# Two transformer layers: memory attention, then softmax attention, with gated feed-forward

A Trainium2 kernel in Tile, and a series of changes to it. Each change is traced through the code, then its result is given.

The kernel keeps eight `[128, 512]` row tiles in `xs` and updates them through memory attention, a feed-forward block, softmax attention and a second feed-forward block. In the first part `queries` builds the query features, `turn_memory` turns the memory matrices into `m`, and `fold` multiplies each head of `m` by its summed output weights into `mw`, whose column `LAST` holds `z` so that `read` gets the denominators from the same matmul. Sixteen block DMAs first place `m_in` in the first two heads of `mw`, viewed as `squares`, and the vector engine transposes the 32 by 32 blocks into `m`. PSUM tiles rotate through eight slots of tag `mm`, and weights rotate through pools such as `wop` (six slots) and `wffn` (one slot per tag). The framework derives waits from each tile's reads and writes, `tc.issue_after` adds edges on one engine, and `tc.manual_schedule` keeps the Pool engine in code order.

## The inputs

The reference program's inputs, by name, type and shape:

~~~text
L0_attn_hidden_states: float32 [2, 512, 512]
L0_attn_Wq: float32 [4096, 512]
L0_attn_bq: float32 [4096]
L0_attn_Wk: float32 [1024, 512]
L0_attn_bk: float32 [1024]
L0_attn_Wv: float32 [1024, 512]
L0_attn_bv: float32 [1024]
L0_attn_Wo: float32 [512, 4096]
L0_attn_M: float32 [8, 128, 128]
L0_attn_z: float32 [8, 128]
L0_ffn_w_gate: float32 [1376, 512]
L0_ffn_w_up: float32 [1376, 512]
L0_ffn_w_down: float32 [512, 1376]
L1_attn_Wqkv: float32 [512, 384]
L1_attn_bqkv: float32 [384]
L1_attn_Wo: float32 [128, 512]
L1_attn_bo: float32 [512]
L1_ffn_w_gate: float32 [1376, 512]
L1_ffn_w_up: float32 [1376, 512]
L1_ffn_w_down: float32 [512, 1376]
~~~

## The kernel

This version passes the check below. Parts that the changes do not touch are left out, as marked.

~~~python
import math
from contextlib import ExitStack
import concourse.bass as bass
import concourse.tile as tile
from concourse import mybir
from concourse.bass import ts
from concourse.masks import make_identity
from concourse._compat import with_exitstack
F32 = mybir.dt.float32
F32R = mybir.dt.float32r
I32, I16, I8 = mybir.dt.int32, mybir.dt.int16, mybir.dt.int8
PE = mybir.EngineType.PE
AF = mybir.ActivationFunctionType
ALU = mybir.AluOpType
AX = mybir.AxisListType
PSUM = bass.MemoryType.PSUM
P = 128
B, S, HID = 2, 512, 512
NT = S // P
NK = HID // P
NH, G, D = 8, 4, 128
INTER = 1376
CHUNKS = [(i, min(P, INTER - i)) for i in range(0, INTER, P)]
GROUPS = [4, 4, 3]
LN_EPS = 1e-5
DEN_EPS = 1e-6
LAST = HID - 1
SQ = 32
LENT = 3
TOP12 = -4096
BELOW_HALF = 0.5 - 2.0**-13
@with_exitstack
def kernel_body(
    ctx: ExitStack,
    tc: tile.TileContext,
    x_in: bass.AP,
    wq_in: bass.AP,
    bq_in: bass.AP,
    wo0_in: bass.AP,
    m_in: bass.AP,
    z_in: bass.AP,
    gu0_in: bass.AP,
    wd0_in: bass.AP,
# ... lines 44 to 51 left out
):
    nc = tc.nc
    ctx.enter_context(tc.manual_schedule(engines={mybir.EngineType.Pool}))
    const = ctx.enter_context(tc.tile_pool(name="const", bufs=1))
    wffn = ctx.enter_context(tc.tile_pool(name="wffn", bufs=1))
    xp = ctx.enter_context(tc.tile_pool(name="xp", bufs=8))
    xtp = ctx.enter_context(tc.tile_pool(name="xtp", bufs=2))
    small = ctx.enter_context(tc.tile_pool(name="small", bufs=4))
    ps = ctx.enter_context(tc.tile_pool(name="ps", bufs=8, space=PSUM))
    ident = const.tile([P, P], F32, tag="ident", name="ident")
    ones = const.tile([P, P], F32, tag="ones", name="ones")
    wqkv = const.tile([P, NK, 3 * D], F32, tag="wqkv", name="wqkv")
    bv = const.tile([P, D], F32, tag="bv", name="bv")
    wo1 = const.tile([D, HID], F32, tag="wo1", name="wo1")
    bo = const.tile([P, HID], F32, tag="bo", name="bo")
    fill = const.tile([P, 16], F32, tag="fill", name="fill")
    nc.gpsimd.memset(fill[0:1, 0:1], 0.0)
    def psum(name):
        return ps.tile([P, 512], F32, tag="mm", name=name)
    xs = [[], []]
    def load_x(b, tiles=range(NT)):
        for t in tiles:
            x = xp.tile([P, HID], F32, tag="x", name=f"x_{b}_{t}")
            eng = nc.scalar if b == 0 and t == 1 else nc.sync
            eng.dma_start(x, x_in[b, ts(t, P), :])
            xs[b].append(x)
    load_x(0, range(2))
    bq = const.tile([D, NH], F32, tag="bq", name="bq")
    z = const.tile([D, NH], F32, tag="z", name="z")
    nc.vector.memset(ones, 1.0)
    make_identity(nc, ident)
    ln_eps = const.tile([P, 1], F32, tag="ln_eps", name="ln_eps")
    nc.vector.memset(ln_eps, LN_EPS)
    minus_half = const.tile([P, 1], F32, tag="minus_half", name="minus_half")
    nc.vector.memset(minus_half, -0.5)
    den_eps = const.tile([P, 1], F32, tag="den_eps", name="den_eps")
    nc.vector.memset(den_eps, DEN_EPS)
    below_half = const.tile([P, 1], F32, tag="below_half", name="below_half")
    nc.vector.memset(below_half, -BELOW_HALF)
    rise = psum("rise")
    for _ in range(8):
        nc.tensor.matmul(rise[:, :P], ones, ones, start=True, stop=True)
    copies = []
    def transposed(rows, name, in_turn=False):
        xt = xtp.tile([P, NK, S], F32, tag="xt", name=f"xt_{name}")
        done = None
        for k in range(NK):
            pt = psum(f"pt_{name}_{k}")
            with ExitStack() as tied:
                if in_turn and k:
                    tied.enter_context(tc.issue_after(done.ins))
                for t in range(NT):
                    done = nc.tensor.transpose(pt[:, ts(t, P)], rows[t][:, ts(k, P)], ident)
            move = nc.vector.tensor_copy if k == 1 or k % 2 > in_turn else nc.scalar.copy
            copies.append(move(xt[:, k, :], pt))
        return xt
    taken = {}
    def layernorm_stats(row, name):
        st = small.tile([P, 6], F32, tag="st", name=f"st_{name}")
        taken[name] = nc.vector.bn_stats(st, row)
        mv = small.tile([P, 2], F32, tag="mv", name=f"mv_{name}", bufs=8)
        nc.vector.bn_aggr(mv, st)
        return root(mv, name)
    def root(mv, name):
        rstd = small.tile([P, 1], F32, tag="rstd", name=f"rstd_{name}", bufs=8)
        nc.gpsimd.tensor_tensor(rstd, mv[:, 1:2], ln_eps, ALU.add)
        nc.gpsimd.tensor_tensor(rstd, rstd, minus_half, ALU.pow)
        return mv, rstd
    def layernorm_apply(out, row, stats):
        mv, rstd = stats
        nc.vector.tensor_scalar(
            out, row, mv[:, 0:1], rstd, ALU.subtract, ALU.mult
        )
    def cut_to_12(y):
        yi = y.bitcast(I32)
        nc.vector.tensor_single_scalar(yi, yi, TOP12, ALU.bitwise_and)
    def truncated_parts(pool, y, n, name):
        a = pool.tile([P, S], I8, tag="tr_a", name=f"ta_{name}")
        b = pool.tile([P, S], I16, tag="tr_b", name=f"tb_{name}")
        nc.scalar.activation(a[:n], y, AF.Relu, bias=below_half[:n])
        nc.scalar.activation(b[:n], y, AF.Relu, bias=below_half[:n], scale=-1.0)
        return a, b
    def largest(blocks, name):
        k = len(blocks)
        mx = small.tile([P, k], F32, tag=f"mx{k}", name=f"mx_{name}", bufs=1)
        for i, w in enumerate(blocks):
            nc.vector.reduce_max(mx[:, i : i + 1], w, AX.X)
        return mx
    def over_partitions(mx, name):
        k = mx.shape[-1]
        pm = psum(f"pmx_{name}")
        nc.tensor.transpose(pm[:k, :P], mx, ident)
        top = small.tile([k, 1], F32, tag=f"top{k}", name=f"top_{name}", bufs=1)
        nc.vector.reduce_max(top, pm[:k, :P], AX.X)
        dg = small.tile([k, k], F32, tag=f"dg{k}", name=f"dg_{name}", bufs=1)
        nc.vector.tensor_scalar_mul(dg, ident[:k, :k], top)
        return dg
    def scales(dg, name):
        k = dg.shape[-1]
        pb = psum(f"pbc_{name}")
        nc.tensor.matmul(pb[:, :k], ones[:k, :], dg, start=True, stop=True)
        sc = const.tile([P, k], F32, tag=f"sc_{name}", name=f"sc_{name}")
        nc.vector.tensor_scalar(sc, pb[:, :k], 1e-30, 3e38, ALU.max, ALU.min)
        inv = const.tile([P, k], F32, tag=f"inv_{name}", name=f"inv_{name}")
        nc.vector.reciprocal(inv, sc)
        return sc, inv
    def compare(junk, t, w, sc, count):
        nc.vector.scalar_tensor_tensor(
            junk, t, sc, w, ALU.mult, ALU.not_equal, accum_out=count
        )
    def total(counts, name):
        tot = small.tile([P, 1], F32, tag="tot", name=f"tot_{name}", bufs=1)
        nc.vector.reduce_sum(tot, counts, AX.X)
        return tot
    def verdict(tot, sc, name):
        k = sc.shape[-1]
        pf = psum(f"pf_{name}")
        nc.tensor.matmul(pf[:, :1], ones, tot, start=True, stop=True)
        yes = small.tile([P, 1], F32, tag="yes", name=f"yes_{name}", bufs=1)
        nc.vector.tensor_scalar(yes, pf[:, :1], 0.0, None, ALU.is_equal)
        no = small.tile([P, 1], F32, tag="no", name=f"no_{name}", bufs=1)
        nc.vector.tensor_scalar(no, pf[:, :1], 0.0, None, ALU.not_equal)
        flag = const.tile([1, 1], I32, tag=f"flag_{name}", name=f"flag_{name}")
        nc.vector.tensor_copy(flag, yes[0:1, 0:1])
        eff = const.tile([P, k], F32, tag=f"eff_{name}", name=f"eff_{name}")
        nc.vector.tensor_scalar(eff, sc, yes, no, ALU.mult, ALU.add)
        return flag, eff
    def branch(flag):
        return nc.values_load(flag[0:1, 0:1], engines=[PE], min_val=0, max_val=1)
    def up_weights(gu_in, name, chunks=range(len(CHUNKS))):
        gus = []
        for c in chunks:
            i, n = CHUNKS[c]
            gu = wffn.tile([P, 2, NK, n], F32, tag=f"gu{c}", name=f"gu{name}_{c}")
            at = 2 * HID * i
            nc.sync.dma_start(
                gu.rearrange("p a k i -> p (a k i)"),
                gu_in[at : at + 2 * HID * n].rearrange("(p f) -> p f", p=P),
            )
            gus.append(gu)
        return gus
    def down_weights(wd_in, name):
        wds = []
        for c, (i, n) in enumerate(CHUNKS):
            wd = wdp.tile([P, HID], F32, tag=f"wd{c}", name=f"wd{name}_{c}")
            nc.sync.dma_start(wd[:n], wd_in[i : i + n, :])
            if n < P:
                nc.gpsimd.memset(wd[n:], 0.0)
            wds.append(wd)
        return wds
    def split(b):
        hi = xtp.tile([P, NK, S], F32, tag="xt", name=f"xh_{b}").bitcast(F32R)
        los = [pair_tile(f"xl_{b}_{i}").bitcast(F32R) for i in range(2)]
        his = [hi[:, k, :] for k in range(NK)]
        los = [los[k // 2][:, k % 2, :] for k in range(NK)]
        def block(k):
            pt = psum(f"pt_f0{b}_{k}")
            for t in range(NT):
                nc.tensor.transpose(pt[:, ts(t, P)], xs[b][t][:, ts(k, P)], ident)
            nc.scalar.copy(his[k], pt)
            nc.vector.tensor_sub(los[k], pt, his[k].bitcast(F32))
        return his + los, block
    wop = ctx.enter_context(tc.tile_pool(name="wop", bufs=6))
    def pair_tile(name):
        return wop.tile([P, 2, HID], F32, tag="wo", name=name)
    wqp = ctx.enter_context(tc.tile_pool(name="wqp", bufs=4))
    def query_tile(name):
        return wqp.tile([P, 2, HID], F32, tag="wq", name=name)
    with tc.tile_pool(name="a0w", bufs=1) as a0w, tc.tile_pool(name="a0", bufs=2) as a0:
        wq = []
        for h in range(NH):
            if h % 2 == 0:
                two = query_tile(f"wq{h}").rearrange("p a (k d) -> p a k d", k=NK)
            w = two[:, h % 2]
            nc.sync.dma_start(w, wq_in[h])
            wq.append(w)
            if h == 0:
                load_x(0, range(2, NT))
            elif h == 1:
                nc.sync.dma_start(bq, bq_in)
                nc.sync.dma_start(z, z_in)
        load_x(1)
        m = a0w.tile([D, NH, D], F32, tag="m", name="m")
        wos = []
        for h in range(NH):
            halves = []
            if h == 6:
                gus = up_weights(gu0_in, "0", range(1))
            for j in range(2):
                w = pair_tile(f"wo{h}_{j}")
                nc.sync.dma_start(w, wo0_in[h, :, ts(j, G // 2), :])
                halves.append(w)
            wos.append(halves)
        gus += up_weights(gu0_in, "0", range(1, len(CHUNKS)))
        nc.sync.dma_start(wqkv, wqkv_in.rearrange("(k p) f -> p k f", p=P))
        bqk = const.tile([D, 3], F32, tag="bqk", name="bqk")
        nc.sync.dma_start(bqk, bqk_in)
        nc.sync.dma_start(bv, bv_in.to_broadcast([P, D]))
        nc.sync.dma_start(wo1, wo1_in)
        nc.sync.dma_start(bo, bo_in.to_broadcast([P, HID]))
        mw = a0w.tile([D, NH, HID], F32, tag="mw", name="mw")
        squares = mw[:, :2, :].rearrange("d a (b e) -> d (a b) e", e=D)
        nc.gpsimd.tensor_copy(mw[:, 2, :NH], z)
        for i in range(D // SQ):
            for j in range(D // SQ):
                nc.gpsimd.dma_start(squares[ts(i, SQ), :, ts(j, SQ)], m_in[ts(j, SQ), :, ts(i, SQ)])
        def query_products(pq, xt, h, at):
            for k in range(NK):
                done = nc.tensor.matmul(
                    pq[:, at], wq[h][:, k, :], xt[:, k, at],
                    start=(k == 0), stop=(k == NK - 1),
                )
            return done
        def first_rows(xt, t):
            pt = psum(f"pt_a00_{t}")
            for k in range(NK):
                done = nc.tensor.transpose(pt[:, ts(k, P)], xs[0][t][:, ts(k, P)], ident)
            pt = pt.rearrange("p (k t) -> p k t", k=NK)
            nc.scalar.copy(xt[:, :2, ts(t, P)], pt[:, :2])
            nc.vector.tensor_copy(xt[:, 2:, ts(t, P)], pt[:, 2:])
            return done
        def first_queries(pq, xt):
            done = first_rows(xt, 0)
            for t in range(NT):
                if t + 1 < NT:
                    with tc.issue_after(done.ins):
                        done = first_rows(xt, t + 1)
                with tc.issue_after(done.ins):
                    done = query_products(pq, xt, 0, ts(t, P))
            return done
        elus = []
        def queries(b, xt, h):
            pq = psum(f"pq_{b}_{h}")
            if b == h == 0:
                done = first_queries(pq, xt)
            else:
                done = query_products(pq, xt, h, slice(0, S))
            e = a0.tile([D, S], F32, tag="e", name=f"e_{b}_{h}")
            nc.scalar.activation(e, pq, AF.Exp, bias=bq[:, h : h + 1])
            r = a0.tile([D, S], F32, tag="r", name=f"r_{b}_{h}")
            nc.scalar.activation(r, pq, AF.Relu, bias=bq[:, h : h + 1])
            q = a0.tile([D, S], F32, tag="q", name=f"q_{b}_{h}", bufs=16)
            elus.append(nc.vector.scalar_tensor_tensor(q, e, 1.0, r, ALU.min, ALU.add))
            qs[b].append(q)
            return done
        def turn_memory():
            for i in range(2):
                nc.vector.transpose(
                    m[:, 4 * i : 4 * i + 4, :].rearrange("d h e -> d (h e)"), mw[:, i, :]
                )
        def sum_weights(eng, h):
            w, w1 = wos[h]
            eng.tensor_add(w, w, w1)
            s = a0.tile([D, HID], F32, tag="wos", name=f"wos{h}", bufs=4)
            eng.tensor_add(s, w[:, 0, :], w[:, 1, :])
            wos[h] = s
        def fold(h):
            p = psum(f"pmw_{h}")
            nc.tensor.matmul(p, m[:, h, :], wos[h], start=True, stop=True)
            c = small.tile([P, 1], F32, tag="col", name=f"col_{h}", bufs=2)
            nc.scalar.mul(c, p[:, LAST:], -1.0)
            nc.scalar.activation(mw[:, h, :LAST], p[:, :LAST], AF.Identity, bias=c)
        def read(b, t, between):
            x = xs[b][t]
            ys, steps = [], []
            for h0 in range(0, NH, 4):
                four = []
                den = small.tile([P, 4], F32, tag="den", name=f"den_{b}_{t}_{h0}")
                for j in range(4):
                    po = psum(f"po0_{b}_{t}_{h0 + j}")
                    nc.tensor.matmul(
                        po, qs[b][h0 + j][:, ts(t, P)], mw[:, h0 + j, :],
                        start=True, stop=True,
                    )
                    nc.scalar.activation(
                        den[:, j : j + 1], po[:, LAST:], AF.Identity, bias=den_eps
                    )
                    four.append(po)
                nc.vector.reciprocal(den, den)
                for j in range(4):
                    d = den[:, j : j + 1]
                    if h0 + j < LENT:
                        y = a0.tile([P, HID], F32, tag="y", name=f"y_{b}_{t}_{j}", bufs=3)
                        nc.scalar.activation(
                            y[:, :LAST], four[j][:, :LAST], AF.Copy, scale=d
                        )
                        if ys:
                            nc.gpsimd.tensor_add(
                                ys[0][:, :LAST], ys[0][:, :LAST], y[:, :LAST]
                            )
                        ys.append(y)
                    else:
                        steps.append(nc.vector.scalar_tensor_tensor(
                            x[:, :LAST], four[j][:, :LAST], d, x[:, :LAST], ALU.mult, ALU.add
                        ))
            between(steps)
            nc.gpsimd.tensor_add(x[:, :LAST], x[:, :LAST], ys[0][:, :LAST])
            return steps
        def ternary(eng, out, w, factor):
            if eng is nc.scalar:
                eng.activation(out, w, AF.Copy, scale=factor)
            else:
                eng.tensor_scalar(out, w, factor, None, ALU.mult)
        counts = const.tile([P, 2 * len(CHUNKS)], F32, tag="counts", name="counts")
        def check_up(c, a):
            n = CHUNKS[c][1]
            w = gus[c][:, a].rearrange("p k i -> p (k i)")
            t = a0.tile([P, NK * P], F32R, tag="t", name=f"t_{c}_{a}")
            ternary(nc.scalar, t[:, : NK * n], w, inv_up[:, a : a + 1])
            junk = a0.tile([P, NK * P], I8, tag="junk", name=f"junk_{c}_{a}", bufs=1)
            i = 2 * c + a
            compare(
                junk[:, : NK * n], t[:, : NK * n].bitcast(F32), w,
                sc_up[:, a : a + 1], counts[:, i : i + 1],
            )
        checks = [(c, a) for c in range(len(CHUNKS)) for a in range(2)]
        qs = [[], []]
        xt = xtp.tile([P, NK, S], F32, tag="xt", name="xt_a00")
        with tc.issue_after(queries(0, xt, 0).ins):
            queries(0, xt, 1)
        for h in range(2, NH):
            queries(0, xt, h)
            if h == 4:
                sum_weights(nc.gpsimd, 0)
                sum_weights(nc.vector, 1)
            elif h == 6:
                xt1 = transposed(xs[1], "a01")
                sum_weights(nc.vector, 2)
                with tc.issue_after(elus[5].ins):
                    turn_memory()
        sum_weights(nc.gpsimd, 3)
        for h in range(NH):
            queries(1, xt1, h)
            if h == 0:
                nc.gpsimd.tensor_copy(mw[:, :, LAST], z)
                sum_weights(nc.vector, 4)
                sum_weights(nc.gpsimd, 5)
                fold(0)
                fold(1)
                with tc.issue_after(elus[6].ins):
                    mx_up = largest(
                        [gus[0][:, a].rearrange("p k i -> p (k i)") for a in range(2)], "up"
                    )
            elif h == 1:
                top_up = over_partitions(mx_up, "up")
            elif h == 2:
                sc_up, inv_up = scales(top_up, "up")
                fold(2)
                fold(3)
                sum_weights(nc.vector, 6)
                sum_weights(nc.gpsimd, 7)
            elif h == 3:
                fold(4)
            elif h == 5:
                fold(5)
                fold(6)
            elif h == 6:
                fold(7)
# ... lines 410 to 413 left out
        def norm_a0(i, steps):
            b, t = order[i]
            with tc.issue_after(steps[1].ins):
                stats = layernorm_stats(xs[b][t], f"a0{b}_{t}")
            with tc.issue_after(steps[-1].ins):
                mv, rstd = stats
                off = small.tile([P, 1], F32, tag="off", name=f"off_{i}")
                nc.vector.tensor_scalar(off, mv[:, 0:1], rstd, -1.0, ALU.mult, ALU.mult)
            nc.scalar.activation(xs[b][t], xs[b][t], AF.Identity, bias=off, scale=rstd)
        def divided(c, a):
            n = CHUNKS[c][1]
            if c not in ts_up:
                t = query_tile(f"tu_{c}").bitcast(F32R)
                ts_up[c] = t.rearrange("p a (k i) -> p a k i", k=NK)
                if n < P:
                    nc.gpsimd.memset(ts_up[c][:, :, :, n:].bitcast(F32), 0.0)
            ternary(nc.scalar, ts_up[c][:, a, :, :n], gus[c][:, a], inv_up[:, a : a + 1])
        ts_up, x2 = {}, []
        for i, (b, t) in enumerate(order):
# ... lines 433 to 435 left out
            if i == 3:
                tot_up = total(counts, "up")
            elif i == 4:
                flag_up, eff_up = verdict(tot_up, sc_up, "up")
            if i in (3, 4, 5):
                for a in range(2):
# ... lines 442 to 449 left out
    fp = ctx.enter_context(tc.tile_pool(name="fp", bufs=2))
    def inter_tiles(name, dtype=F32):
        return [
            [
                fp.tile([P, n, S], dtype, tag=f"it{b}{g}", name=f"it_{name}{b}{g}", bufs=1)
                for g, n in enumerate(GROUPS)
            ]
            for b in range(B)
        ]
    wdp = ctx.enter_context(tc.tile_pool(name="wdp", bufs=1))
    wds = down_weights(wd0_in, "0")
    with tc.tile_pool(name="f0", bufs=2) as f0:
        ternary_up = branch(flag_up)
        silu_scale = const.tile([P, 1], F32, tag="silu_scale", name="silu_scale")
# ... lines 464 to 466 left out
        for b in range(B):
            nc.gpsimd.memset(its[b][2][CHUNKS[-1][1] :, 2, :].bitcast(F32), 0.0)
        def up(b, c, behind=()):
            n = CHUNKS[c][1]
            t = ts_up[c]
            pp = [psum(f"pg_f0{b}_{c}"), psum(f"pu_f0{b}_{c}")]
            with tc.If(ternary_up > 0) as way:
                for a in range(2):
                    for i in range(2 * NK):
                        nc.tensor.matmul(
                            pp[a], t[:, a, i % NK, :], x2[b][i],
                            start=(i == 0), stop=(i == 2 * NK - 1),
                        )
            with way.Else():
                for a in range(2):
                    for i in range(2 * NK):
                        nc.tensor.matmul(
                            pp[a][:n], gus[c][:, a, i % NK, :],
                            x2[b][i].bitcast(F32),
                            start=(i == 0), stop=(i == 2 * NK - 1),
                        )
            sg = fp.tile([P, S], F32, tag="sg", name=f"sg_f0{b}_{c}")
            with ExitStack() as tied:
                for step in behind:
                    tied.enter_context(tc.issue_after(step.ins))
                nc.scalar.activation(sg[:n], pp[0][:n], AF.Silu, scale=silu_scale[:n])
            y = f0.tile([P, S], F32, tag="y", name=f"y_f0{b}_{c}")
# ... lines 494 to 499 left out
            nc.vector.scalar_tensor_tensor(
                it[:n], tb[:n], 128.0, ta[:n], ALU.min, ALU.subtract
            )
            inter[b].append(it)
# ... lines 504 to 509 left out
        counts_d = const.tile([P, len(CHUNKS)], F32, tag="counts_d", name="counts_d")
        nc.gpsimd.memset(counts_d, 0.0)
        td = []
        def check_down(c):
            if c % 2 == 0:
                pair = wffn.tile([P, 2, NK, P], F32, tag=f"gu{c // 2}", name=f"td_{c}")
                td.extend(pair[:, a].rearrange("p k i -> p (k i)") for a in range(2))
            ternary(nc.gpsimd, td[c].bitcast(F32R), wds[c], inv_d)
            junk = f0.tile([P, HID], I8, tag="tr_a", name=f"junk_d{c}")
            compare(junk, td[c], wds[c], sc_d, counts_d[:, c : c + 1])
        def down(b, t):
            pd = psum(f"pd_f0{b}_{t}")
            last = len(CHUNKS) - 1
            with tc.If(ternary_d > 0) as way:
                for c in range(len(CHUNKS)):
                    nc.tensor.matmul(
                        pd, inter[b][c][:, ts(t, P)], td[c].bitcast(F32R),
                        start=(c == 0), stop=(c == last),
                    )
            with way.Else():
                for c in range(len(CHUNKS)):
                    nc.tensor.matmul(
                        pd, inter[b][c][:, ts(t, P)].bitcast(F32), wds[c],
                        start=(c == 0), stop=(c == last),
                    )
            return pd
        pds, ys, stats, moved = {}, {}, {}, {}
        def scaled(i):
            y = f0.tile([P, HID], F32, tag="y", name=f"yd_{i}")
            moved[i] = nc.scalar.activation(y, pds[i], AF.Copy, scale=down_scale)
            cut_to_12(y)
            ys[i] = y
        def added(i, behind=(), late=()):
            b, t = order[i]
            with ExitStack() as tied:
                for step in behind:
                    tied.enter_context(tc.issue_after(step.ins))
                ta, tb = truncated_parts(f0, ys[i], P, f"d{i}")
            x = xs[b][t]
            nc.vector.scalar_tensor_tensor(x, tb, 128.0, x, ALU.min, ALU.subtract)
            with ExitStack() as tied:
                for step in late:
                    tied.enter_context(tc.issue_after(step.ins))
                taken[i] = nc.vector.scalar_tensor_tensor(x, x, -1.0, ta, ALU.mult, ALU.add)
            stats[i] = layernorm_stats(x, f"f0_{i}")
        def f0_down(i):
            if i < len(order):
                pds[i] = down(*order[i])
                scaled(i)
            if 0 <= i - 1 < len(order):
                added(i - 1)
            if 0 <= i - 2 < len(order):
                normed(i - 2)
        def normed(i):
            b, t = order[i]
            n = min(i + 1, len(order) - 1)
            with tc.issue_after(taken[n if t == NT - 1 else f"f0_{n}"].ins):
                layernorm_apply(xs[b][t], xs[b][t], stats[i])
        to_divide[2:2] = [None, None]
        for c in range(3):
            up(0, c)
        parts, block = split(1)
        x2.append(parts)
        for k in range(NK):
            block(k)
        step = up(0, 3)
        with tc.issue_after(step.ins):
            mx_d = largest([wds[0]], "down")
        for c in range(3):
            up(1, c)
        top_d = over_partitions(mx_d, "down")
        for c in range(4, 8):
            up(0, c)
            if c == 4:
                sc_d, inv_d = scales(top_d, "down")
            up(1, c - 1)
            for i in range(2 * c - 8, 2 * c - 6):
                check_down(i)
        up(0, 8)
        up(1, 7)
        check_down(8)
        check_down(9)
        up(0, 9)
        check_down(10)
        up(0, 10)
        tot_d = total(counts_d, "down")
        up(1, 8)
        flag_d, eff_d = verdict(tot_d, sc_d, "down")
        down_scale = const.tile([P, 1], F32, tag="down_scale", name="down_scale")
        nc.vector.tensor_scalar(down_scale, eff_d, -128.0, None, ALU.mult)
        up(1, 9)
        ternary_d = branch(flag_d)
        for i in range(2):
            f0_down(i)
        up(1, 10, moved.values())
        for i in range(2, len(order) - 2):
            f0_down(i)
# ... lines 607 to 616 left out
    def joined_weights(gu_in, c):
        i, n = CHUNKS[c]
        own = wffn.tile([P, 2 * NK * n], F32, tag=f"gu{c}", name=f"gu1_{c}")
        full, half = own[:, : NK * P], own[:, NK * P :]
        gate, up = (
            gu_in[2 * HID * i : 2 * HID * (i + n)]
            .rearrange("(p a k i) -> a p k i", p=P, a=2, k=NK)[a]
            for a in range(2)
        )
        first = full.rearrange("p (k i) -> p k i", k=NK)
        nc.sync.dma_start(first[:, :, :n], gate)
        nc.sync.dma_start(first[:, :, n:], up[:, :, P // 2 :])
        nc.sync.dma_start(half.rearrange("p (k i) -> p k i", k=NK), up[:, :, : P // 2])
        return full, half
    gus = up_weights(gu1_in, "1", range(6, len(CHUNKS) - 1))
    gus.append(joined_weights(gu1_in, len(CHUNKS) - 1))
    wds = down_weights(wd1_in, "1")
    gus = up_weights(gu1_in, "1", range(6)) + gus
    BIG = 4096.0
    MAIN, CROSS = 1.0 + 1.0 / BIG, 1.0 / BIG
    UPPER = 1.0 - 2.0**-13
    cutp = ctx.enter_context(tc.tile_pool(name="cutp", bufs=2))
    def upper(h, src):
        return nc.scalar.activation(h, src, AF.Copy, scale=UPPER)
    def weight_upper(w, h, name):
        upper(h, w)
        big = cutp.tile([P, 512], F32, tag="big", name=f"big_{name}")
        nc.scalar.activation(big, w, AF.Copy, scale=BIG)
        return big
    def weight_parts(w, parts, name, big=None):
        h, l, d = parts
        if big is None:
            big = weight_upper(w, h, name)
        nc.vector.scalar_tensor_tensor(l, h.bitcast(F32), -BIG, big, ALU.mult, ALU.add)
        return nc.vector.tensor_sub(d, l.bitcast(F32), h.bitcast(F32))
    def row_parts(src, parts):
        h, l, d = parts
        upper(h, src)
        nc.vector.tensor_sub(l, src, h.bitcast(F32))
        return nc.vector.scalar_tensor_tensor(
            d, l.bitcast(F32), -BIG, h.bitcast(F32), ALU.mult, ALU.add
        )
    turn = [6, 7, 8, 9, 10, 0, 1, 2, 3, 4, 5]
# ... lines 660 to 662 left out
    def units(tile):
        return [tile[:, i, :] for i in range(tile.shape[1])]
    def take(n):
        got = free[:n]
        del free[:n]
        return got
    def split_up(j, room, bigs=(None, None)):
        c = turn[j]
        n = CHUNKS[c][1]
        for a in range(2):
            up_parts[j, a] = room[3 * a : 3 * a + 3]
            if n == P:
                w = gus[c][:, a].rearrange("p k i -> p (k i)")
            else:
                w = gus[c][a]
            if n == P or a == 0:
                done = weight_parts(w, up_parts[j, a], f"gu{j}_{a}", bigs[a])
# ... lines 680 to 684 left out
        own = wffn.tile([P, 2 * n // P, 512], F32R, tag=f"gu{c}", name=f"ugu_{c}")
# ... lines 686 to 691 left out
    def table(func, behind):
        with tc.issue_after(behind.ins):
            warm = small.tile([1, 1], F32, tag="warm", name=f"warm_{func.name}", bufs=1)
            nc.scalar.activation(warm, ln_eps[0:1], func)
    qkv = []
    for b in range(B):
        if b:
            xt_a1.append(transposed(xs[b], f"a1{b}"))
            with tc.issue_after(copies[-2].ins), tc.issue_after(copies[-1].ins):
                split_up(0, room0)
                split_up(1, room1[:6])
# ... lines 703 to 707 left out
        for j in range(2):
            p = psum(f"pqk_{b}_{j}")
            for k in range(NK):
                nc.tensor.matmul(
                    p, wqkv[:, k, ts(j, D)], xt[:, k, :],
                    start=(k == 0), stop=(k == NK - 1),
                )
# ... lines 715 to 720 left out
        for t in range(NT):
            p = psum(f"pv_{b}_{t}")
            for k in range(NK):
                nc.tensor.matmul(
                    p[:, :D], xt[:, k, ts(t, P)], wqkv[:, k, ts(2, D)],
                    start=(k == 0), stop=(k == NK - 1),
                )
            nc.vector.tensor_add(v[:, t, :], bv, p[:, :D])
        qkv.append((qk[0], qk[1], v))
    room2 = room1[6:] + take(4)
    with tc.issue_after(moved.ins):
        bigs2 = [
            weight_upper(
# ... lines 734 to 738 left out
    def scores(b):
        qt, kt, _ = qkv[b]
        got = []
        for t in range(NT):
            p = psum(f"psc_{b}_{t}")
            nc.tensor.matmul(p, qt[:, ts(t, P)], kt, start=True, stop=True)
            got.append((p, small.tile([P, 1], F32, tag="mx", name=f"mx_{b}_{t}", bufs=8)))
        def maxima(tiles):
            for t in tiles:
                p, mx = got[t]
                nc.vector.reduce_max(mx, p, AX.X)
                done = nc.vector.tensor_scalar_mul(mx, mx, -scale)
            return done
        return got, maxima
    def exponentials(b, got, behind={}):
        sums = small.tile([P, NT], F32, tag="sums", name=f"sums_{b}")
# ... lines 755 to 787 left out
    ot2 = query_tile("ot")
    def values(b, pt, cuts):
        ot = ot2[:, b, :]
        w = S // cuts
        for i in range(cuts):
            po = psum(f"pot_{b}_{i}")
            for k in range(NT):
                nc.tensor.matmul(
                    po[:, :w], qkv[b][2][:, k, :], pt[:, k, ts(i, w)],
                    start=(k == 0), stop=(k == NT - 1),
                )
            (nc.vector.tensor_copy if b else nc.scalar.copy)(ot[:, ts(i, w)], po[:, :w])
        ots.append(ot)
    def scalar_norm(x, stats, name):
        mv, rstd = stats
        off = small.tile([P, 1], F32, tag="off", name=f"off1_{name}")
        nc.gpsimd.tensor_scalar(off, mv[:, 0:1], rstd, -1.0, ALU.mult, ALU.mult)
        nc.scalar.activation(x, x, AF.Identity, bias=off, scale=rstd)
    def output(b, t):
        p = psum(f"po1_{b}_{t}")
        nc.tensor.matmul(p, ots[b][:, ts(t, P)], wo1, start=True, stop=True)
        return p
    def attended(b, t, p):
        x = xs[b][t]
        nc.vector.scalar_tensor_tensor(
            x, p, probs[b][1][:, t : t + 1], x, ALU.mult, ALU.add
        )
    def norm_a1(b, t):
        x = xs[b][t]
        scalar_norm(x, layernorm_stats(x, f"a1{b}_{t}"), f"a1{b}_{t}")
    def rows_room(b, name):
        if b == 0:
            tiles = [
                wop.tile([P, 2, 512], F32R, tag="wo", name=f"{name}_{i}") for i in range(6)
            ]
        else:
            tiles = [
                xtp.tile([P, NK, S], F32R, tag="xt", name=f"{name}_{i}") for i in range(2)
            ] + [wqp.tile([P, 2, 512], F32R, tag="wq", name=f"{name}_{i}") for i in range(2, 4)]
        return [u for t in tiles for u in units(t)]
    def split_rows(b, room, behind=None):
        parts, pts = [], []
        def turn(k):
            pt = psum(f"pt_f1{b}_{k}")
            with ExitStack() as tied:
                if behind and k:
                    tied.enter_context(tc.issue_after(pts[k - 1][1].ins))
                for t in range(NT):
                    turned = nc.tensor.transpose(
                        pt[:, ts(t, P)], xs[b][t][:, ts(k, P)], ident
                    )
            pts.append((pt, turned))
# ... lines 840 to 874 left out
    evicted = [fp.tile([P, S], F32, tag="sg", name=f"ev_{i}") for i in range(2)]
    for i in range(2):
        evicted += units(query_tile(f"ev_q{i}"))
    def products(b, j, a):
        h, l, d = (u.rearrange("p (k i) -> p k i", k=NK) for u in up_parts[j, a])
        pc, pm = psum(f"pc_{b}_{j}_{a}"), psum(f"pm_{b}_{j}_{a}")
        passes = [
            [(w[:, k], x3[b][k][i], (pm, pm, pc)[i]) for i, w in enumerate((h, l, d))]
            for k in range(NK)
        ]
        return pc, pm, passes
# ... lines 886 to 899 left out
    def sum_up(pc, pm):
        ev = evicted.pop(0)
        evicted.append(ev)
        nc.scalar.activation(ev, pc, AF.Copy, scale=CROSS)
        nc.vector.scalar_tensor_tensor(ev, pm, MAIN, ev, ALU.mult, ALU.add)
        return ev
# ... lines 906 to 922 left out
    def up1(b, j):
        n = CHUNKS[turn[j]][1]
        g = j // 4
        if (b, g) not in its:
            its[b, g] = fp.tile(
# ... lines 928 to 945 left out
    def split_down():
        c = turn[len(down_parts)]
        parts = take(3)
        weight_parts(wds[c], parts, f"wd{c}")
        down_parts.append(parts)
        free.append(wdp.tile([P, 512], F32R, tag=f"wd{c}", name=f"uwd_{c}"))
    def split_tile(b, t):
        got = []
        for g, k in enumerate(GROUPS):
            room = take(3)
            src = its[b, g][:, :, ts(t, P)]
            parts = [u[:, : k * P].rearrange("p (k i) -> p k i", k=k) for u in room]
            row_parts(src, parts)
            got.append((room, parts))
        return got
    def down1(b, t, got, cuts):
        x = xs[b][t]
        w = HID // cuts
        st = small.tile([P, cuts, 6], F32, tag=f"st{cuts}", name=f"st_{b}_{t}")
# ... lines 965 to 983 left out
        mv = small.tile([P, 2], F32, tag="mv", name=f"mv_f1_{b}_{t}", bufs=8)
# ... lines 985 to 988 left out
        else:
            rstd = small.tile([P, 1], F32, tag="rstd", name=f"rstd_f1_{b}_{t}", bufs=8)
# ... lines 991 to 999 left out
    free.extend(units(const.tile([P, 3, 512], F32R, tag="wqkv", name="u_wqkv")))
    for tag in ("wo1", "bo"):
        free.append(const.tile([P, 512], F32R, tag=tag, name=f"u_{tag}"))
# ... lines 1003 to 1032 left out
    for i, (b, t) in enumerate(order):
        down1(b, t, quarters[i], 2 if i == len(order) - 1 else 1)
        if i + 2 < len(order):
            quarters.append(split_tile(*order[i + 2]))
def _gate_up(gate, up):
    import numpy as np
    both = np.stack([gate, up]).reshape(2, INTER, NK, P)
    return np.concatenate(
        [both[:, i : i + n].transpose(3, 0, 2, 1).reshape(-1) for i, n in CHUNKS]
    )
def kernel(**inputs):
# ... lines 1044 to 1067 left out
    for name, a in laid.items():
        a = np.ascontiguousarray(a)
        arrays[f"in_{name}"] = a
        args.append(
            nc.dram_tensor(
# ... lines 1073 to 1075 left out
    args.append(nc.dram_tensor("out_0", (B, S, HID), F32, kind="ExternalOutput").ap())
# ... lines 1077 to 1081 left out
~~~

## The check

Each version is built for the chip and then run in the instruction-level simulator with its race detector on. The run must end, and the outputs must be finite and agree with the reference within bounds. A version can fail by a data race (a PSUM bank conflict among them), a semaphore race, a deadlock, NaN or inf, wrong values, a read of memory that it has not written, or a refusal by the build. The simulator fills memory that was never written with NaN and refuses most reads of bytes that still belong to an earlier tile. Tile gives a tile its slot at its first write; tiles of one tag take their slots in the order in which the code first writes them, while other ready work may be reordered; a deadlock over slots is found when the kernel is built.

## Change 1, to the kernel above

~~~diff
--- before.py
+++ after.py
@@ -251,7 +251,6 @@
         nc.sync.dma_start(bo, bo_in.to_broadcast([P, HID]))
         mw = a0w.tile([D, NH, HID], F32, tag="mw", name="mw")
         squares = mw[:, :2, :].rearrange("d a (b e) -> d (a b) e", e=D)
-        nc.gpsimd.tensor_copy(mw[:, 2, :NH], z)
         for i in range(D // SQ):
             for j in range(D // SQ):
                 nc.gpsimd.dma_start(squares[ts(i, SQ), :, ts(j, SQ)], m_in[ts(j, SQ), :, ts(i, SQ)])
~~~

The change deletes the Pool copy of `z` into `mw[:, 2, :NH]` that stood before the block DMAs into `squares`. Two things are to be checked: whether the `squares` DMAs are correctly ordered against every other access to `mw` without that copy, and whether every element of `mw[:, 2, :]` that `read` uses is written by `fold` or the later copy of `z`.

`squares` is `mw[:, :2, :]` seen as eight heads of 128 columns, since 2 × 512 = 8 × 128. Each of the sixteen DMAs writes its own 32 × 8 × 32 block, so they need no order among themselves. They are now the first writers of `mw`, the one tile of its tag. Each block spans all eight heads, so both reads in `turn_memory`, `mw[:, 0, :]` and `mw[:, 1, :]`, depend on all sixteen. The Trainium skill, "DMA: Bandwidth & Descriptors", states that data has landed once the full increment of 16 has arrived. The later copy of `z`, `fold(0)` and `fold(1)` overwrite bytes that the transposes read; they follow in the code and are held as writes after reads.

The deleted copy wrote columns 0 to 7 of head 2, outside `squares`. `read` streams the 512 columns of `mw[:, h0 + j, :]`. For head 2, `fold(2)` writes columns 0 to 510 through `mw[:, h, :LAST]`, and `nc.gpsimd.tensor_copy(mw[:, :, LAST], z)` writes column 511. That is all 512, each written before `read` uses it.

Verdict: it passes the check.

Result: the version passed the check.

## Change 2, to the kernel above

This one passes the check and is taken as given; a later change starts from it.

~~~diff
--- before.py
+++ after.py
@@ -232,6 +232,7 @@
                 nc.sync.dma_start(z, z_in)
         load_x(1)
         m = a0w.tile([D, NH, D], F32, tag="m", name="m")
+        nc.sync.dma_start(m, m_in)
         wos = []
         for h in range(NH):
             halves = []
~~~

## Change 3, to the kernel above

~~~diff
--- before.py
+++ after.py
@@ -296,9 +296,10 @@
             return done
         def turn_memory():
             for i in range(2):
-                nc.vector.transpose(
-                    m[:, 4 * i : 4 * i + 4, :].rearrange("d h e -> d (h e)"), mw[:, i, :]
-                )
+                pt = psum(f"pt_m_{i}")
+                for j in range(4):
+                    nc.tensor.transpose(pt[:, ts(j, P)], m[:, 4 * i + j, :], ident)
+                nc.scalar.copy(m[:, 4 * i : 4 * i + 4, :].rearrange("d h e -> d (h e)"), pt)
         def sum_weights(eng, h):
             w, w1 = wos[h]
             eng.tensor_add(w, w, w1)
~~~

The change makes `turn_memory` transpose each head of `m` on the tensor engine into a PSUM tile and copy the result back into `m`, in place of the vector transposes from `mw`. Two things are to be checked: whether `m` holds the data of `m_in` before `nc.tensor.transpose` reads it, and whether each `pt_m_{i}` gets and frees its `mm` slot without blocking other PSUM tiles.

`m` is declared by `m = a0w.tile([D, NH, D], F32, tag="m", name="m")`. The lines from there to the call of `turn_memory` are all printed. The block DMAs among them deliver `m_in` into `squares`, which is `mw[:, :2, :]`, and not into `m`. The writer of `m` is now `nc.scalar.copy` inside `turn_memory`, which reads `pt` and so runs after the transposes. At `i = 0` four `nc.tensor.transpose` instructions read heads 0 to 3 of a tile that holds nothing but the simulator's NaN, and they fill the 4 × 128 columns of `pt_m_0` with it.

`pt_m_{i}` is `[P, 512]` in F32, 2 KiB per partition, one of the eight `mm` slots. Its one reader, the scalar copy, frees it. The `pq` and `pt_a01` tiles before it are read by scalar and vector instructions that take nothing from `m`, so slots turn over and nothing blocks. The slots hold; the data does not. On a chip leftover SBUF bytes would enter `fold` in place of the memory matrices.

Verdict: it produces NaN or inf.

Result: the version produced NaN or inf.

~~~text
NonfiniteError: pt_m_0_381 has 65536 nan elements, 100%
~~~

## Change 4, on top of change 1

~~~diff
--- before.py
+++ after.py
@@ -232,6 +232,7 @@
                 nc.sync.dma_start(z, z_in)
         load_x(1)
         m = a0w.tile([D, NH, D], F32, tag="m", name="m")
+        squares = wffn.tile([D, NH, D], F32, tag="gu1", name="squares")
         wos = []
         for h in range(NH):
             halves = []
@@ -250,7 +251,7 @@
         nc.sync.dma_start(wo1, wo1_in)
         nc.sync.dma_start(bo, bo_in.to_broadcast([P, HID]))
         mw = a0w.tile([D, NH, HID], F32, tag="mw", name="mw")
-        squares = mw[:, :2, :].rearrange("d a (b e) -> d (a b) e", e=D)
+        nc.gpsimd.tensor_copy(mw[:, :, LAST], z)
         for i in range(D // SQ):
             for j in range(D // SQ):
                 nc.gpsimd.dma_start(squares[ts(i, SQ), :, ts(j, SQ)], m_in[ts(j, SQ), :, ts(i, SQ)])
@@ -295,8 +296,10 @@
             return done
         def turn_memory():
             for i in range(2):
+                heads = slice(4 * i, 4 * i + 4)
                 nc.vector.transpose(
-                    m[:, 4 * i : 4 * i + 4, :].rearrange("d h e -> d (h e)"), mw[:, i, :]
+                    m[:, heads, :].rearrange("d h e -> d (h e)"),
+                    squares[:, heads, :].rearrange("d h e -> d (h e)"),
                 )
         def sum_weights(eng, h):
             w, w1 = wos[h]
~~~

The change gives `squares` its own tile under tag `gu1` of `wffn`, has `turn_memory` read it there, and adds an early copy of `z` into `mw[:, :, LAST]`. Two things are to be checked: whether `squares` and `gu0_1` can take the single `gu1` slot in first-write order without a circular wait, and whether `mw[:, :, LAST]` holds `z` when `read` uses it.

`wffn` has `bufs=1`, and slots go by first write. The load of `gu0_1`, in `gus += up_weights(gu0_in, "0", range(1, len(CHUNKS)))`, stands before the block DMAs, so `gu0_1` owns `gu1` and the first `squares` DMA waits for its release, although its `tile()` call came earlier. Readers of `gu0_1` include the `way.Else()` matmuls of `up(1, 1)`, which also read `x2[1]`. `split(1)` builds that with `pair_tile` tiles of tag `wo`, first written after all sixteen weight halves.

Those halves need Pool. `sum_weights(nc.gpsimd, 0)` stands behind the `squares` DMA in Pool's code order. Until it runs, `wo0_0` and `wo0_1` stay held, and `wos1` and `wos2` cannot precede `wos0`, so `wo1_0` and `wo2_0` stay too. Only `wo1_1` and `wo2_1` are freed, for `wo3_0` and `wo3_1`, whose sum is also on Pool. All six slots are held and `wo4_0` waits. Pool waits for `gu0_1`, which waits for Pool.

`mw[:, :, LAST]` is no trouble: `fold` writes only `:LAST`, and both copies put `z` there.

Verdict: it deadlocks.

Result: the version deadlocked.

~~~text
DeadlockException: Deadlock detected!
Tile wo4_0_167 (needed by I-168, InstDMACopy from kernel.py::243) is waiting for a slot of tag 'wo' of pool 'wop' (bufs=6); all of that tag's slots are held by wo0_0_151, wo0_1_153, wo1_0_155, wo2_0_159, wo3_0_163, wo3_1_165.
Tile squares_150 (needed by I-213, InstDMACopy from kernel.py::257) is waiting for a slot of tag 'gu1' of pool 'wffn' (bufs=1); all of that tag's slots are held by gu0_1_185.
Tile gu1_6_2643 (needed by I-2644, InstDMACopy from kernel.py::187) is waiting for a slot of tag 'gu6' of pool 'wffn' (bufs=1); all of that tag's slots are held by gu0_6_195.
Tile gu1_7_2645 (needed by I-2646, InstDMACopy from kernel.py::187) is waiting for a slot of tag 'gu7' of pool 'wffn' (bufs=1); all of that tag's slots are held by gu0_7_197.
[cut]
~~~

## Change 5, on top of change 1

~~~diff
--- before.py
+++ after.py
@@ -25,7 +25,6 @@
 LN_EPS = 1e-5
 DEN_EPS = 1e-6
 LAST = HID - 1
-SQ = 32
 LENT = 3
 TOP12 = -4096
 BELOW_HALF = 0.5 - 2.0**-13
@@ -250,10 +249,7 @@
         nc.sync.dma_start(wo1, wo1_in)
         nc.sync.dma_start(bo, bo_in.to_broadcast([P, HID]))
         mw = a0w.tile([D, NH, HID], F32, tag="mw", name="mw")
-        squares = mw[:, :2, :].rearrange("d a (b e) -> d (a b) e", e=D)
-        for i in range(D // SQ):
-            for j in range(D // SQ):
-                nc.gpsimd.dma_start(squares[ts(i, SQ), :, ts(j, SQ)], m_in[ts(j, SQ), :, ts(i, SQ)])
+        nc.gpsimd.tensor_copy(mw[:, :, LAST], z)
         def query_products(pq, xt, h, at):
             for k in range(NK):
                 done = nc.tensor.matmul(
@@ -278,7 +274,6 @@
                 with tc.issue_after(done.ins):
                     done = query_products(pq, xt, 0, ts(t, P))
             return done
-        elus = []
         def queries(b, xt, h):
             pq = psum(f"pq_{b}_{h}")
             if b == h == 0:
@@ -290,14 +285,15 @@
             r = a0.tile([D, S], F32, tag="r", name=f"r_{b}_{h}")
             nc.scalar.activation(r, pq, AF.Relu, bias=bq[:, h : h + 1])
             q = a0.tile([D, S], F32, tag="q", name=f"q_{b}_{h}", bufs=16)
-            elus.append(nc.vector.scalar_tensor_tensor(q, e, 1.0, r, ALU.min, ALU.add))
+            nc.vector.scalar_tensor_tensor(q, e, 1.0, r, ALU.min, ALU.add)
             qs[b].append(q)
             return done
         def turn_memory():
             for i in range(2):
-                nc.vector.transpose(
-                    m[:, 4 * i : 4 * i + 4, :].rearrange("d h e -> d (h e)"), mw[:, i, :]
-                )
+                pt = psum(f"pt_m_{i}")
+                for j in range(4):
+                    nc.tensor.transpose(pt[:, ts(j, P)], m[:, 4 * i + j, :], ident)
+                nc.scalar.copy(m[:, 4 * i : 4 * i + 4, :].rearrange("d h e -> d (h e)"), pt)
         def sum_weights(eng, h):
             w, w1 = wos[h]
             eng.tensor_add(w, w, w1)
@@ -372,25 +368,22 @@
             queries(0, xt, h)
             if h == 4:
                 sum_weights(nc.gpsimd, 0)
+                turn_memory()
                 sum_weights(nc.vector, 1)
             elif h == 6:
                 xt1 = transposed(xs[1], "a01")
                 sum_weights(nc.vector, 2)
-                with tc.issue_after(elus[5].ins):
-                    turn_memory()
         sum_weights(nc.gpsimd, 3)
         for h in range(NH):
             queries(1, xt1, h)
             if h == 0:
-                nc.gpsimd.tensor_copy(mw[:, :, LAST], z)
                 sum_weights(nc.vector, 4)
                 sum_weights(nc.gpsimd, 5)
                 fold(0)
                 fold(1)
-                with tc.issue_after(elus[6].ins):
-                    mx_up = largest(
-                        [gus[0][:, a].rearrange("p k i -> p (k i)") for a in range(2)], "up"
-                    )
+                mx_up = largest(
+                    [gus[0][:, a].rearrange("p k i -> p (k i)") for a in range(2)], "up"
+                )
             elif h == 1:
                 top_up = over_partitions(mx_up, "up")
             elif h == 2:
~~~

The change removes `squares` and its block DMAs, has `turn_memory` transpose `m` on the tensor engine and copy it back, and moves that call and the `z` copy earlier. Two things are to be checked: whether `mw[:, :, LAST]` keeps `z` through the writes of `fold` until `read`, and whether `m` has been written from `m_in` before `nc.tensor.transpose` reads it.

`nc.gpsimd.tensor_copy(mw[:, :, LAST], z)` now stands right after `mw` is declared, and it reads the `z` that `nc.sync.dma_start(z, z_in)` loads. `fold` writes `mw[:, h, :LAST]`, columns 0 to 510 of each head. Column 511 is outside every one of those eight writes, so it still holds `z` when `read` takes its denominators from `po[:, LAST:]`. The first place holds.

`turn_memory` is called under `if h == 4:` and reads `m[:, 4 * i + j, :]` on the tensor engine. The lines from the declaration of `m` to that call are all printed, and with the block DMAs gone none of them carries `m_in` into SBUF. The one writer of `m` among them is `nc.scalar.copy` in `turn_memory` itself, and it needs `pt` first. So at `i = 0` the four transposes take heads 0 to 3 unwritten, as NaN, and fill all 4 × 128 columns of `pt_m_0` with NaN. The copy would carry that into `m` and `fold` into `mw`. A chip would compute on stale bytes there.

Verdict: it produces NaN or inf.

Result: the version produced NaN or inf.

~~~text
NonfiniteError: pt_m_0_312 has 65536 nan elements, 100%
~~~

## Change 6, on top of change 2

~~~diff
--- before.py
+++ after.py
@@ -252,7 +252,6 @@
         nc.sync.dma_start(bo, bo_in.to_broadcast([P, HID]))
         mw = a0w.tile([D, NH, HID], F32, tag="mw", name="mw")
         squares = mw[:, :2, :].rearrange("d a (b e) -> d (a b) e", e=D)
-        nc.gpsimd.tensor_copy(mw[:, 2, :NH], z)
         for i in range(D // SQ):
             for j in range(D // SQ):
                 nc.gpsimd.dma_start(squares[ts(i, SQ), :, ts(j, SQ)], m_in[ts(j, SQ), :, ts(i, SQ)])
~~~

The change deletes the Pool copy of `z` into `mw[:, 2, :NH]`, keeping both the direct DMA into `m` and the block DMAs into `squares`. Two things are to be checked: whether the `squares` DMAs fill all of `mw[:, :2, :]` before `turn_memory` reads it without that copy ahead of them, and whether `fold` reads `m` only after the transposes replace the directly loaded data.

Each block DMA writes `squares[ts(i, SQ), :, ts(j, SQ)]`, 32 partitions by 8 heads by 32 columns, or 8192 elements. With `i` and `j` each running over 4 values, sixteen disjoint blocks give 131072 elements, exactly 128 × 2 × 512, which is all of `mw[:, :2, :]`. The deleted copy wrote `mw[:, 2, :NH]`, in head 2, so it supplied none of these. Both reads in `turn_memory` overlap every block, and each transpose waits for the completion of all sixteen DMAs. Head 2 itself is complete before `read`: `fold(2)` writes columns 0 to 510 and the copy of `z` under `if h == 0:` writes column 511.

`m` has two kinds of writer, in code order: `nc.sync.dma_start(m, m_in)`, then two vector transposes covering heads 0 to 3 and 4 to 7. The second kind overwrites the first, so it waits for the DMA to complete. `fold` comes in the later loop, and its matmul reads `m[:, h, :]`, a read after the transpose's write. It sees the turned matrices only, for all eight heads.

Verdict: it passes the check.

Result: the version passed the check.
